# Embedding lookup, pairwise dot-product interactions, then a three-layer MLP

A Trainium2 kernel in raw Bass, and a series of changes to it. Each change is traced through the code, then its result is given.

The kernel handles B = 2048 rows as 16 tiles of 128 in GROUPS = 4 groups; F is 32, D is 16, DENSE is 16, H1 is 512 and H2 is 256. The 19 small fields (eleven of 4 SPAN-row blocks, eight of 5, so CAND = 1344) are looked up by one-hot matmuls against a table split into three bf16 parts, and the L = 13 large ones are gathered by Pool into `emb`. DVE masks and reduces the candidates and multiplies shifted copies of `emb` into the four pieces of `prod`, PE sums over D by accumulating transposes, ACT and DVE split the result into two fp32r parts in `feat`, and PE runs the three dense layers one group behind. Until the first products overwrite it, `prod` also serves as staging space for the table and the whole weights, and in the passing kernel for the flat ids. Only semaphores order the five engine streams and the DMA queues; several semaphores start with an increment that stands for buffers free at the start.

## The inputs

The reference program's inputs, by name, type and shape:

~~~text
dense_ctx: float32 [2048, 16]
ids: int32 [2048, 32]
tbl_0: float32 [1000, 16]
tbl_1: float32 [12500, 16]
tbl_2: float32 [125000, 16]
tbl_3: float32 [1000, 16]
tbl_4: float32 [1000, 16]
tbl_5: float32 [1000, 16]
tbl_6: float32 [1000, 16]
tbl_7: float32 [1000, 16]
tbl_8: float32 [1250, 16]
tbl_9: float32 [125000, 16]
tbl_10: float32 [1250, 16]
tbl_11: float32 [1250, 16]
tbl_12: float32 [12500, 16]
tbl_13: float32 [125000, 16]
tbl_14: float32 [1250, 16]
tbl_15: float32 [125000, 16]
tbl_16: float32 [125000, 16]
tbl_17: float32 [1000, 16]
tbl_18: float32 [1000, 16]
tbl_19: float32 [12500, 16]
tbl_20: float32 [1250, 16]
tbl_21: float32 [1250, 16]
tbl_22: float32 [1000, 16]
tbl_23: float32 [1250, 16]
tbl_24: float32 [12500, 16]
tbl_25: float32 [12500, 16]
tbl_26: float32 [1000, 16]
tbl_27: float32 [1250, 16]
tbl_28: float32 [12500, 16]
tbl_29: float32 [12500, 16]
tbl_30: float32 [125000, 16]
tbl_31: float32 [1000, 16]
W_top1: float32 [512, 512]
b_top1: float32 [512]
W_top2: float32 [512, 256]
b_top2: float32 [256]
W_top3: float32 [256, 1]
~~~

## The kernel

This version passes the check below.

~~~python
P = 128
SPAN = 256
MOST_ROWS = 1280
MOST_SMALL = 19
def field_order(sizes):
    small = sorted((f for f, v in enumerate(sizes) if v <= MOST_ROWS), key=lambda f: (-(-sizes[f] // SPAN), f))
    small = small[:MOST_SMALL]
    return small, [f for f in range(len(sizes)) if f not in small]
def shifted_pairs(fields):
    return [(i, (i + k) % fields) for k in range(1, fields // 2 + 1)
            for i in range(fields if 2 * k < fields else fields // 2)]
def build(nc, dense, ids_flat, ids_small, ids_large, large, tbl, widths, w1, b1, w2, b2, w3, consts, out):
    import concourse.bass as bass
    from concourse import mybir
    from contextlib import ExitStack
    fp32, fp32r, bf16, i32 = mybir.dt.float32, mybir.dt.float32r, mybir.dt.bfloat16, mybir.dt.int32
    ALU, ACT = mybir.AluOpType, mybir.ActivationFunctionType
    B, L = ids_large.shape
    S = len(widths)
    F = S + L
    D = large[0].shape[1]
    DENSE = dense.shape[1]
    H1, H2 = w2.shape
    TILES = B // P
    GT = 4
    GROUPS = TILES // GT
    GB = GT * P
    HB = 2 * P
    HALVES = B // HB
    AHEAD = GT - 1
    KEEP_AHEAD = AHEAD - 1
    NPAIR = F * (F - 1) // 2
    KT1, KT2, KT3 = (NPAIR + DENSE) // P, H1 // P, H2 // P
    WRAP = F // 2
    ROW = F * D
    SHIFTS = P // F
    CAND = sum(widths)
    HIGHS = max(widths) // D
    FEW = min(widths) // D
    N_FEW = sum(w == FEW * D for w in widths)
    COLS_FEW = N_FEW * FEW * D
    OFF = [sum(widths[:f]) for f in range(S)]
    ctx = ExitStack()
    with ctx:
        def sb(name, shape, dt=fp32):
            return ctx.enter_context(nc.sbuf_tensor(name, shape, dt))
        def pb(name, shape):
            return ctx.enter_context(nc.psum_tensor(name, shape, fp32))
        def sem(name):
            return ctx.enter_context(nc.semaphore(name))
        w1_sb = sb("w1_sb", [P, 2, KT1 * H1], fp32r)
        w2_sb = sb("w2_sb", [P, 2, KT2 * H2], fp32r)
        feat = sb("feat", [P, 2, 2, KT1, GB], fp32r)
        h1 = sb("h1", [P, 2, KT2, GB], fp32r)
        h1_whole = [sb(f"h1_whole{s}", [P, GB]) for s in range(2)]
        w3_sb = sb("w3_sb", [P, KT3])
        b1_sb = sb("b1_sb", [P, KT2])
        b2_sb = sb("b2_sb", [P, KT3])
        consts_sb = sb("consts_sb", [P, consts.shape[1]])
        ident = consts_sb[:, 0:P]
        low_no = consts_sb[:, P:P + 2]
        high_no = consts_sb[:, P + 2:P + 2 + HIGHS]
        idx = [sb(f"idx{s}", [P, L], i32) for s in range(GT)]
        emb = [sb(f"emb{s}", [P, (F + WRAP) * D]) for s in range(GT)]
        prod = sb("prod", [P, KT1, P * D])
        h2 = sb("h2", [P, KT3, GB])
        y = sb("y", [1, GB])
        dense_all = sb("dense_all", [P, TILES, DENSE])
        low_b = sb("low_b", [P, S * B // P], bf16)
        ids_s = sb("ids_s", [P, TILES, S], i32)
        mask = sb("mask", [P, TILES * S, HIGHS])
        masked = sb("masked", [P, CAND])
        low_all = sb("low_all", [P, S * HB], bf16)
        onehot = [sb(f"onehot{s}", [P, 2, S * HB], bf16) for s in range(2)]
        parts = sb("parts", [P, 3, 2 * CAND], bf16)
        prod_flat = prod[:, :, :].rearrange("p k c -> p (k c)")
        tbl_sb = prod_flat[:, 0:2 * CAND]
        W1_AT = 2 * P * D
        W2_AT = W1_AT + KT1 * H1
        IDS_AT = W2_AT + KT2 * H2
        w1_whole = prod_flat[:, W1_AT:W2_AT]
        w2_whole = prod_flat[:, W2_AT:IDS_AT]
        ids_f = prod_flat[:, IDS_AT:IDS_AT + S * B // P].bitcast(i32)
        low_dram = nc.dram_tensor("low_dram", (S * B,), bf16).ap()
        cand = pb("cand", [P, 3 * 512])
        pairsT = [pb(f"pairsT{s}", [P, KT1, P]) for s in range(2)]
        dense_ps = [pb(f"dense_ps{s}", [P, GB]) for s in range(2)]
        y_ps = pb("y_ps", [P, GB])
        prep_in = sem("prep_in")
        tbl_in = sem("tbl_in")
        weights_in = sem("weights_in")
        small_in = sem("small_in")
        dense_in = sem("dense_in")
        idx_in = [sem(f"idx_in{s}") for s in range(GT)]
        gathered = [sem(f"gathered{s}") for s in range(GT)]
        low_int = sem("low_int")
        low_ready = sem("low_ready")
        low_stored = sem("low_stored")
        low_in = sem("low_in")
        high_ready = sem("high_ready")
        part_ready = [sem(f"part_ready{k}") for k in range(2)]
        rest_ready = [sem(f"rest_ready{k}") for k in range(2)]
        onehot_ready = sem("onehot_ready")
        cand_ready = sem("cand_ready")
        mask_ready = sem("mask_ready")
        cand_used = sem("cand_used")
        kept = sem("kept")
        wrapped = sem("wrapped")
        multiplied = sem("multiplied")
        prod_used = sem("prod_used")
        tiles_started = sem("tiles_started")
        weight_part = sem("weight_part")
        dense_placed = sem("dense_placed")
        feat_first = sem("feat_first")
        feat_out = sem("feat_out")
        h1_first = sem("h1_first")
        h1_whole_out = sem("h1_whole_out")
        h1_out = sem("h1_out")
        dense_done = sem("dense_done")
        dense_out = sem("dense_out")
        y_done = sem("y_done")
        y_out = sem("y_out")
        stored = sem("stored")
        ND = KT2 + KT3
        block = ctx.enter_context(nc.Block())
        @block.sync
        def _(sp):
            idx_t = ids_large.rearrange("(t p) f -> t p f", p=P)
            sp.dma_start(ids_f, ids_flat).then_inc(prep_in, 16)
            for t in range(1, GT):
                sp.dma_start(idx[t][:, :], idx_t[t, :, :]).then_inc(idx_in[t], 16)
            sp.wait_ge(low_ready, 1)
            sp.dma_start(low_dram.rearrange("(p c) -> p c", p=P), low_b[:, :]).then_inc(low_stored, 16)
            sp.wait_ge(low_stored, 16)
            def load_low(h):
                row = low_dram[h * S * HB:(h + 1) * S * HB]
                sp.dma_start(low_all[:, :], row.partition_broadcast(P)).then_inc(low_in, 16)
            load_low(0)
            sp.dma_start(consts_sb[:, :], consts).then_inc(prep_in, 16)
            sp.dma_start(ids_s[:, :, :], ids_small.rearrange("(t p) f -> p t f", p=P)).then_inc(prep_in, 16)
            sp.dma_start(dense_all[:, :, :], dense.rearrange("(t p) f -> p t f", p=P)).then_inc(dense_in, 16)
            sp.dma_start(w1_whole.rearrange("p (k n) -> p k n", k=KT1),
                         w1.rearrange("(k p) n -> p k n", p=P)).then_inc(weights_in, 16)
            sp.dma_start(w2_whole.rearrange("p (k n) -> p k n", k=KT2),
                         w2.rearrange("(k p) n -> p k n", p=P)).then_inc(weights_in, 16)
            sp.dma_start(w3_sb[:, :], w3).then_inc(small_in, 16)
            sp.dma_start(b1_sb[:, :], b1).then_inc(small_in, 16)
            sp.dma_start(b2_sb[:, :], b2).then_inc(small_in, 16)
            for h in range(1, HALVES):
                sp.wait_ge(onehot_ready, 2 * h)
                load_low(h)
                for t in (2 * h, 2 * h + 1):
                    if t >= GT:
                        sp.wait_ge(gathered[t % GT], t // GT * 16 * L)
                        sp.dma_start(idx[t % GT][:, :], idx_t[t, :, :]).then_inc(idx_in[t % GT], 16)
            out_g = out.rearrange("(g b) o -> g o b", g=GROUPS)
            for g in range(GROUPS):
                sp.wait_ge(y_out, g + 1)
                sp.dma_start(out_g[g, :, :], y[:, :]).then_inc(stored, 16)
            sp.wait_ge(stored, GROUPS * 16 + 16)
        @block.gpsimd
        def _(pool):
            def gather(g, q):
                pool.wait_ge(multiplied, g * (GT * KT1) + KT1 * (q + 1))
                pool.wait_ge(idx_in[q], g * 16 + 16)
                pool.sem_inc(tiles_started, 1)
                for f in range(L):
                    nc.gpsimd.indirect_dma_start(
                        out=emb[q][:, (S + f) * D:(S + f + 1) * D], out_offset=None, in_=large[f],
                        in_offset=bass.IndirectOffsetOnAxis(ap=idx[q][:, f:f + 1], axis=0),
                    ).then_inc(gathered[q], 16)
            gather(0, 0)
            pool.wait_ge(weight_part, 2)
            for w, whole in ((w1_sb, w1_whole), (w2_sb, w2_whole)):
                nc.gpsimd.tensor_tensor(w[:, 1, :], whole, w[:, 0, :].bitcast(fp32), ALU.subtract).then_inc(weight_part, 1)
            for q in range(1, GT):
                gather(0, q)
            with pool.Fori(1, GROUPS) as g:
                for q in range(GT):
                    gather(g, q)
        def window(t, first, step, count, size):
            a = t[:, :]
            return bass.AP(a.tensor, a.offset + first, [list(a.ap[0]), [step, count], [1, size]])
        @block.vector
        def _(dve):
            dve.sem_inc(multiplied, GT * KT1)
            dve.wait_ge(prep_in, 16)
            nc.vector.tensor_single_scalar(ids_f, ids_f, SPAN - 1, ALU.bitwise_and).then_inc(low_int, 1)
            dve.wait_ge(low_int, 1)
            nc.vector.tensor_copy(low_b[:, :], ids_f).then_inc(low_ready, 1)
            def make_onehot(half, s):
                dve.wait_ge(low_in, half * 16 + 16)
                for k in range(2):
                    nc.vector.tensor_single_scalar(onehot[s][:, k, :], low_all[:, :], low_no[:, k:k + 1],
                                                   ALU.is_equal).then_inc(onehot_ready, 1)
            def keep(t, q):
                e = emb[q]
                kinds = [(0, N_FEW, 0, FEW), (N_FEW, S - N_FEW, COLS_FEW, HIGHS)]
                tile_mask = mask[:, :, :].rearrange("p (t f) h -> p t f h", f=S)[:, t, :, :]
                dve.wait_ge(cand_used, t + 2)
                for f0, n, c0, m in kinds:
                    last = nc.vector.tensor_tensor(
                        masked[:, c0:c0 + n * m * D].rearrange("p (f h d) -> p f h d", h=m, d=D),
                        masked[:, c0:c0 + n * m * D].rearrange("p (f h d) -> p f h d", h=m, d=D),
                        tile_mask[:, f0:f0 + n, 0:m].unsqueeze(3).to_broadcast([P, n, m, D]), ALU.mult)
                last.then_inc(mask_ready, 1)
                dve.wait_ge(mask_ready, t + 2)
                for f0, n, c0, m in kinds:
                    last = nc.vector.tensor_reduce(
                        e[:, f0 * D:(f0 + n) * D].rearrange("p (f d) -> p f d", d=D),
                        masked[:, c0:c0 + n * m * D].rearrange("p (f h d) -> p f d h", h=m, d=D),
                        mybir.AxisListType.X, ALU.add)
                last.then_inc(kept, 1)
            def multiply(t, q, k):
                e = emb[q]
                dve.wait_ge(prod_used, t * KT1 + (k + 1))
                first = (k * SHIFTS + 1) * D
                whole = SHIFTS if k < KT1 - 1 else SHIFTS - 1
                last = nc.vector.tensor_tensor(
                    prod[:, k, 0:whole * ROW].rearrange("p (k r) -> p k r", r=ROW),
                    window(e, 0, 0, whole, ROW), window(e, first, D, whole, ROW), ALU.mult)
                if whole < SHIFTS:
                    last = nc.vector.tensor_tensor(prod[:, k, whole * ROW:whole * ROW + ROW // 2],
                                                   e[:, 0:ROW // 2], e[:, ROW // 2:ROW], ALU.mult)
                last.then_inc(multiplied, 1)
            def second_feat(t, g, q):
                dve.wait_ge(feat_first, t + 1)
                at = slice(q * P, (q + 1) * P)
                nc.vector.tensor_tensor(feat[:, 1, :, :, at][:, g % 2, :, :], pairsT[q % 2][:, :, :],
                                        feat[:, 0, :, :, at][:, g % 2, :, :].bitcast(fp32), ALU.subtract).then_inc(feat_out, 1)
            def second_h1(G, n):
                dve.wait_ge(h1_first, G * KT2 + (n + 1))
                nc.vector.tensor_tensor(h1[:, 1, n, :], h1_whole[n % 2][:, :], h1[:, 0, n, :].bitcast(fp32),
                                        ALU.subtract).then_inc(h1_out, 1)
            for k in range(2):
                half = slice(k * CAND, (k + 1) * CAND)
                dve.wait_ge(part_ready[k], 1)
                nc.vector.tensor_tensor(tbl_sb[:, half], tbl_sb[:, half], parts[:, 0, half], ALU.subtract).then_inc(rest_ready[k], 1)
            for k in range(2):
                half = slice(k * CAND, (k + 1) * CAND)
                dve.wait_ge(rest_ready[k], 1)
                dve.wait_ge(part_ready[k], 2)
                nc.vector.tensor_tensor(parts[:, 2, half], tbl_sb[:, half], parts[:, 1, half], ALU.subtract).then_inc(part_ready[k], 1)
            dve.wait_ge(prep_in, 3 * 16)
            make_onehot(0, 0)
            nc.vector.tensor_single_scalar(ids_s[:, :, :], ids_s[:, :, :], SPAN.bit_length() - 1,
                                           ALU.logical_shift_right).then_inc(high_ready, 1)
            dve.wait_ge(high_ready, 1)
            nc.vector.tensor_tensor(
                mask[:, :, :], ids_s[:, :, :].rearrange("p t f -> p (t f)").unsqueeze(2).to_broadcast([P, TILES * S, HIGHS]),
                high_no.unsqueeze(1).to_broadcast([P, TILES * S, HIGHS]), ALU.is_equal).then_inc(mask_ready, 1)
            make_onehot(1, 1)
            dve.wait_ge(mask_ready, 1)
            keep(0, 0)
            def group(g, first, last):
                for q in range(GT):
                    t = g * GT + q
                    dve.wait_ge(wrapped, t + 1)
                    dve.wait_ge(gathered[q], g * (16 * L) + 16 * L)
                    multiply(t, q, 0)
                    multiply(t, q, 1)
                    if q % 2 == 0 and not last:
                        dve.wait_ge(cand_ready, t + 2)
                        make_onehot(g * 2 + (q // 2 + 2), q // 2)
                    if first and q == 0:
                        dve.wait_ge(weight_part, 4)
                    if not first and q == 2:
                        second_h1(g - 1, 0)
                        second_h1(g - 1, 1)
                    multiply(t, q, 2)
                    multiply(t, q, 3)
                    if first and q == 0:
                        nc.vector.memset(prod[:, KT1 - 1, (P - DENSE) * D:P * D], 0.0).then_inc(dense_placed, 1)
                        keep(1, 1)
                    if q:
                        second_feat(t - 1, g, q - 1)
                    elif not first:
                        second_feat(t - 1, g - 1, GT - 1)
                    if not first and q == 2:
                        second_h1(g - 1, 2)
                        second_h1(g - 1, 3)
                    if not (last and q >= 2):
                        keep(t + KEEP_AHEAD, (q + KEEP_AHEAD) % GT)
            group(0, True, False)
            with dve.Fori(1, GROUPS - 1) as g:
                group(g, False, False)
            group(GROUPS - 1, False, True)
            second_feat(TILES - 1, GROUPS - 1, GT - 1)
            for n in range(KT2):
                second_h1(GROUPS - 1, n)
        @block.tensor
        def _(pe):
            pe.sem_inc(prod_used, KT1)
            def look_up(t, q):
                pe.wait_ge(onehot_ready, t + 2 - q % 2)
                pe.wait_ge(cand_used, t + 1)
                s, c = q // 2, (q % 2) * P
                for f in range(S):
                    for k in range(2):
                        for part in range(3):
                            last = nc.tensor.matmul(
                                cand[:, OFF[f]:OFF[f] + widths[f]],
                                onehot[s][:, k, f * HB + c:f * HB + c + P],
                                parts[:, part, k * CAND + OFF[f]:k * CAND + OFF[f] + widths[f]],
                                start=(k == 0 and part == 0), stop=(k == 1 and part == 2))
                last.then_inc(cand_ready, 1)
            def transpose_and_sum(t, q):
                pe.wait_ge(feat_out, t + 1)
                for k in range(KT1):
                    if k == KT1 - 1:
                        pe.wait_ge(dense_placed, t + 2)
                    pe.wait_ge(multiplied, t * KT1 + (GT * KT1 + k + 1))
                    src = prod[:, k, :].rearrange("p (q d) -> p d q", d=D)
                    for d in range(D):
                        last = nc.tensor.matmul(pairsT[q % 2][:, k, :], src[:, d, :], ident, is_transpose=True,
                                                start=(d == 0), stop=(d == D - 1))
                    last.then_inc(prod_used, 1)
            def product(ps, w, x, n, m, kt):
                for k in range(kt):
                    for i, j in ((0, 0), (0, 1), (1, 0)):
                        last = nc.tensor.matmul(ps[:, :], w[:, i, k * n + m * P:k * n + (m + 1) * P], x(j, k),
                                                start=(k + i + j == 0), stop=(k == kt - 1 and i == 1))
                last.then_inc(dense_done, 1)
            def layer_12(G, n):
                pe.wait_ge(dense_out, G * ND + (n + 1))
                if n < KT2:
                    if n == 0:
                        pe.wait_ge(feat_out, G * GT + (GT + 2))
                    product(dense_ps[n % 2], w1_sb, lambda j, k: feat[:, j, :, k, :][:, G % 2, :], H1, n, KT1)
                else:
                    if n == KT2:
                        pe.wait_ge(h1_out, G * KT2 + (KT2 + 2))
                    product(dense_ps[n % 2], w2_sb, lambda j, k: h1[:, j, k, :], H2, n - KT2, KT2)
            def layer_3(G):
                pe.wait_ge(dense_out, G * ND + (ND + 2))
                for k in range(KT3):
                    last = nc.tensor.matmul(y_ps[0:1, :], w3_sb[:, k:k + 1], h2[:, k, :],
                                            start=(k == 0), stop=(k == KT3 - 1))
                last.then_inc(y_done, 1)
            def dense_piece(G, q):
                if q < GT - 1:
                    layer_12(G, 2 * q)
                    layer_12(G, 2 * q + 1)
                else:
                    layer_3(G)
            for k in range(2):
                pe.wait_ge(part_ready[k], 3)
            for t in range(AHEAD):
                look_up(t, t)
            pe.wait_ge(small_in, 3 * 16)
            pe.wait_ge(prep_in, 3 * 16)
            def group(g, first, last):
                for q in range(GT):
                    t = g * GT + q
                    if first and q == 0:
                        transpose_and_sum(t, q)
                        look_up(AHEAD, AHEAD)
                        pe.wait_ge(weight_part, 4)
                        continue
                    if not (last and q):
                        look_up(t + AHEAD, (q + AHEAD) % GT)
                    transpose_and_sum(t, q)
                    if not first:
                        dense_piece(g - 1, q)
            group(0, True, False)
            with pe.Fori(1, GROUPS - 1) as g:
                group(g, False, False)
            group(GROUPS - 1, False, True)
            for q in range(GT):
                dense_piece(GROUPS - 1, q)
        @block.scalar
        def _(act):
            act.sem_inc(feat_out, 2)
            act.sem_inc(cand_used, 1)
            act.sem_inc(dense_out, 2)
            act.sem_inc(h1_out, 2)
            act.sem_inc(stored, 16)
            act.dma_start(idx[0][:, :], ids_large[0:P, :]).then_inc(idx_in[0], 16)
            act.dma_start(tbl_sb, tbl).then_inc(tbl_in, 16)
            act.wait_ge(tbl_in, 16)
            for k in range(2):
                half = slice(k * CAND, (k + 1) * CAND)
                nc.scalar.copy(parts[:, 0, half], tbl_sb[:, half]).then_inc(part_ready[k], 1)
            for k in range(2):
                half = slice(k * CAND, (k + 1) * CAND)
                act.wait_ge(rest_ready[k], 1)
                nc.scalar.copy(parts[:, 1, half], tbl_sb[:, half]).then_inc(part_ready[k], 1)
            act.wait_ge(weights_in, 2 * 16)
            for w, whole in ((w1_sb, w1_whole), (w2_sb, w2_whole)):
                nc.scalar.copy(w[:, 0, :], whole).then_inc(weight_part, 1)
            def store_cand(t):
                if not (isinstance(t, int) and t == 0):
                    act.wait_ge(kept, t)
                act.wait_ge(cand_ready, t + 1)
                nc.scalar.copy(masked[:, :], cand[:, 0:CAND]).then_inc(cand_used, 1)
            def wrap(t, q):
                act.wait_ge(kept, t + 1)
                nc.scalar.copy(emb[q][:, ROW:ROW + WRAP * D], emb[q][:, 0:WRAP * D]).then_inc(wrapped, 1)
            def place_dense(t):
                act.wait_ge(prod_used, t * KT1 + KT1)
                nc.scalar.copy(prod[:, KT1 - 1, (P - DENSE) * D:P * D].rearrange("p (f d) -> p f d", d=D)[:, :, 0],
                               dense_all[:, t, :]).then_inc(dense_placed, 1)
            def first_feat(t, g, q):
                act.wait_ge(prod_used, t * KT1 + 2 * KT1)
                nc.scalar.copy(feat[:, 0, :, :, q * P:(q + 1) * P][:, g % 2, :, :], pairsT[q % 2][:, :, :]
                               ).then_inc(feat_first, 1)
            def dense_piece(G, q):
                if q < GT - 1:
                    for n in (2 * q, 2 * q + 1):
                        act.wait_ge(dense_done, G * ND + (n + 1))
                        if n < KT2:
                            act.wait_ge(h1_out, G * KT2 + (n + 1))
                            nc.scalar.activation(h1_whole[n % 2][:, :], dense_ps[n % 2][:, :], ACT.Relu,
                                                 bias=b1_sb[:, n:n + 1]).then_inc(dense_out, 1)
                            act.wait_ge(dense_out, G * ND + (n + 3))
                            nc.scalar.copy(h1[:, 0, n, :], h1_whole[n % 2][:, :]).then_inc(h1_first, 1)
                        else:
                            m = n - KT2
                            nc.scalar.activation(h2[:, m, :], dense_ps[n % 2][:, :], ACT.Relu,
                                                 bias=b2_sb[:, m:m + 1]).then_inc(dense_out, 1)
                else:
                    act.wait_ge(y_done, G + 1)
                    act.wait_ge(stored, G * 16 + 16)
                    nc.scalar.copy(y[:, :], y_ps[0:1, :]).then_inc(y_out, 1)
            store_cand(0)
            wrap(0, 0)
            store_cand(1)
            act.wait_ge(dense_in, 16)
            def group(g, first, last):
                for q in range(GT):
                    t = g * GT + q
                    if first and q == 0:
                        act.wait_ge(dense_placed, 1)
                    place_dense(t)
                    if first and q == 0:
                        wrap(1, 1)
                        store_cand(2)
                    if not (last and q >= 2):
                        wrap(t + KEEP_AHEAD, (q + KEEP_AHEAD) % GT)
                    if not (last and q):
                        store_cand(t + AHEAD)
                    first_feat(t, g, q)
                    if not first:
                        dense_piece(g - 1, q)
            act.wait_ge(small_in, 3 * 16)
            group(0, True, False)
            with act.Fori(1, GROUPS - 1) as g:
                group(g, False, False)
            group(GROUPS - 1, False, True)
            for q in range(GT):
                dense_piece(GROUPS - 1, q)
def kernel(**inputs):
    import numpy as np
    import concourse.bacc as bacc
    from concourse import mybir
    from concourse.bass_utils import run_bass_kernel_spmd as run
    ids = np.asarray(inputs["ids"])
    B, F = ids.shape
    tables = [np.asarray(inputs[f"tbl_{f}"]) for f in range(F)]
    D = tables[0].shape[1]
    small, large = field_order([t.shape[0] for t in tables])
    order = small + large
    row_of = {}
    for i in range(F - 1):
        for j in range(i + 1, F):
            row_of[i, j] = len(row_of)
    w1 = np.asarray(inputs["W_top1"])
    rows = [row_of[min(order[i], order[j]), max(order[i], order[j])] for i, j in shifted_pairs(F)]
    rows += range(len(rows), w1.shape[0])
    highs = [-(-tables[f].shape[0] // SPAN) for f in small]
    blocks = []
    for f, n in zip(small, highs):
        padded = np.zeros((n * SPAN, D), np.float32)
        padded[:tables[f].shape[0]] = tables[f]
        blocks.append(padded.reshape(n, 2, P, D).transpose(2, 1, 0, 3).reshape(P, 2, n * D))
    tbl = np.concatenate(blocks, axis=2)
    HB = 2 * P
    ids_flat = np.ascontiguousarray(ids[:, small].reshape(B // HB, HB, len(small)).transpose(0, 2, 1)).reshape(P, -1)
    consts = np.zeros((P, P + 2 + max(highs)), np.float32)
    consts[:, :P] = np.eye(P, dtype=np.float32)
    consts[:, P] = np.arange(P)
    consts[:, P + 1] = np.arange(P, 2 * P)
    consts[:, P + 2:] = np.arange(max(highs))
    b1, b2, w3 = (np.asarray(inputs[k]) for k in ("b_top1", "b_top2", "W_top3"))
    host = {
        "dense": np.asarray(inputs["dense_ctx"]),
        "ids_flat": ids_flat,
        "ids_small": np.ascontiguousarray(ids[:, small]),
        "ids_large": np.ascontiguousarray(ids[:, large]),
        "tbl": tbl.reshape(P, -1),
        "w1": np.ascontiguousarray(w1[rows]),
        "b1": np.ascontiguousarray(b1.reshape(-1, P).T),
        "w2": np.asarray(inputs["W_top2"]),
        "b2": np.ascontiguousarray(b2.reshape(-1, P).T),
        "w3": np.ascontiguousarray(w3.reshape(-1, P).T),
        "consts": consts,
    }
    names = list(host)
    for f in large:
        host[f"tbl_{f}"] = tables[f]
    nc = bacc.Bacc("TRN2", target_bir_lowering=False, num_devices=1)
    ap = {k: nc.dram_tensor(f"in_{k}", v.shape, mybir.dt.from_np(v.dtype), kind="ExternalInput").ap()
          for k, v in host.items()}
    out = nc.dram_tensor("out_y", (B, 1), mybir.dt.float32, kind="ExternalOutput").ap()
    build(nc, ap["dense"], ap["ids_flat"], ap["ids_small"], ap["ids_large"], [ap[f"tbl_{f}"] for f in large],
          ap["tbl"], [n * D for n in highs], ap["w1"], ap["b1"], ap["w2"], ap["b2"], ap["w3"], ap["consts"], out)
    r = run(nc, [{f"in_{k}": v for k, v in host.items()}], core_ids=[0])
    return r.results[0]["out_y"]
~~~

## The check

Each version is built for the chip and then run in the instruction-level simulator with its race detector on. The run must end, and the outputs must be finite and agree with the reference within bounds. A version can fail by a data race (a PSUM bank conflict among them), a semaphore race, a deadlock, NaN or inf, wrong values, a read of memory that it has not written, or a refusal by the build. The simulator fills memory that was never written with NaN and refuses most reads of bytes that still belong to an earlier tile.

## Change 1, to the kernel above

~~~diff
--- before.py
+++ after.py
@@ -75,12 +75,9 @@
         parts = sb("parts", [P, 3, 2 * CAND], bf16)
         prod_flat = prod[:, :, :].rearrange("p k c -> p (k c)")
         tbl_sb = prod_flat[:, 0:2 * CAND]
-        W1_AT = 2 * P * D
-        W2_AT = W1_AT + KT1 * H1
-        IDS_AT = W2_AT + KT2 * H2
-        w1_whole = prod_flat[:, W1_AT:W2_AT]
-        w2_whole = prod_flat[:, W2_AT:IDS_AT]
-        ids_f = prod_flat[:, IDS_AT:IDS_AT + S * B // P].bitcast(i32)
+        w1_whole = prod_flat[:, 2 * CAND:2 * CAND + KT1 * H1]
+        w2_whole = prod_flat[:, 2 * CAND + KT1 * H1:2 * CAND + KT1 * H1 + KT2 * H2]
+        ids_f = prod_flat[:, 2 * CAND + KT1 * H1 + KT2 * H2:2 * CAND + KT1 * H1 + KT2 * H2 + S * B // P].bitcast(i32)
         low_dram = nc.dram_tensor("low_dram", (S * B,), bf16).ap()
         cand = pb("cand", [P, 3 * 512])
         pairsT = [pb(f"pairsT{s}", [P, KT1, P]) for s in range(2)]
~~~

The change places w1_whole, w2_whole and ids_f directly behind tbl_sb in prod_flat, at offsets counted from 2 * CAND instead of 2 * P * D. Two things are to be checked: whether w1_whole lies clear of every prod column that multiply writes before DVE's wait for weight_part at 4, and whether ids_f overlaps no staged buffer that is live at the same time.

`w1_whole` now covers flat columns 2 * CAND = 2688 to 4736. One `prod` piece is P * D = 2048 columns, so `multiply(0, 0, 1)` writes columns 2048 to 4096, and 1408 of them hold first-layer weights. In `group(0, True, False)` that call stands before `dve.wait_ge(weight_part, 4)`. Before it in `group` stand the waits for `wrapped` at 1, `gathered[0]` at 16 * L, and `prod_used` at 1 and 2, which PE's opening increment of KT1 = 4 already meets; DVE's earlier waits are on DMAs, ACT and its own work.

`wrapped` follows ACT's weight copies in ACT's FIFO stream, so ACT's reads are covered. `gathered[0]` comes from `gather(0, 0)`, which Pool issues before `pool.wait_ge(weight_part, 2)` and its subtract on `w1_whole`. Nothing orders that Pool read before the DVE write: a race on `prod`, in which products can replace weights the subtract still needs.

The second place holds. `w2_whole` takes 4736 to 5760 and `ids_f` the 304 columns from 5760, clear of `tbl_sb`. DVE overwrites piece 2, columns 4096 to 6144, only after the wait for 4 and after its own `tensor_copy` of `ids_f`.

Verdict: it fails with a data race.

Result: the version failed with a data race.

~~~text
RaceCondition: Single-core race (core 0)
WRITE(prod) without proper synchronization with prior op READ(prod) which is Pool instruction #19, but this WRITE is only synchronized with Pool instructions through #4.
Prior Instruction I-160 :  PL TensorTensor wait:S[weight_part]>=2 out=[dt.float32r@w1_sb_set+2048:[[4096, 128], [1, 2048]]] in=[dt.float32@prod_set+2688:[[8192, 128], [1, 2048]], dt.float32@w1_sb_set:[[4096, 128], [1, 2048]]] op=AluOpType.subtract  update:S[weight_part]++1
Current Instruction I-512 : DVE TensorTensor wait:S[prod_used]>=2 out=[dt.float32@prod_set+2048:[[8192, 128], [1, 2048]]] in=[dt.float32@emb0_set:[[768, 128], [0, 4], [1, 512]], dt.float32@emb0_set+80:[[768, 128], [16, 4], [1, 512]]] op=AluOpType.mult  update:S[multiplied]++1
~~~

## Change 2, to the kernel above

~~~diff
--- before.py
+++ after.py
@@ -1,7 +1,7 @@
 P = 128
 SPAN = 256
 MOST_ROWS = 1280
-MOST_SMALL = 19
+MOST_SMALL = 18
 def field_order(sizes):
     small = sorted((f for f, v in enumerate(sizes) if v <= MOST_ROWS), key=lambda f: (-(-sizes[f] // SPAN), f))
     small = small[:MOST_SMALL]
@@ -64,8 +64,9 @@
         emb = [sb(f"emb{s}", [P, (F + WRAP) * D]) for s in range(GT)]
         prod = sb("prod", [P, KT1, P * D])
         h2 = sb("h2", [P, KT3, GB])
-        y = sb("y", [1, GB])
+        y_all = sb("y_all", [1, B])
         dense_all = sb("dense_all", [P, TILES, DENSE])
+        ids_f = sb("ids_f", [P, S * B // P], i32)
         low_b = sb("low_b", [P, S * B // P], bf16)
         ids_s = sb("ids_s", [P, TILES, S], i32)
         mask = sb("mask", [P, TILES * S, HIGHS])
@@ -75,12 +76,9 @@
         parts = sb("parts", [P, 3, 2 * CAND], bf16)
         prod_flat = prod[:, :, :].rearrange("p k c -> p (k c)")
         tbl_sb = prod_flat[:, 0:2 * CAND]
-        W1_AT = 2 * P * D
-        W2_AT = W1_AT + KT1 * H1
-        IDS_AT = W2_AT + KT2 * H2
-        w1_whole = prod_flat[:, W1_AT:W2_AT]
-        w2_whole = prod_flat[:, W2_AT:IDS_AT]
-        ids_f = prod_flat[:, IDS_AT:IDS_AT + S * B // P].bitcast(i32)
+        rest = prod_flat[:, 2 * CAND:4 * CAND]
+        w1_whole = prod_flat[:, 4 * CAND:4 * CAND + KT1 * H1]
+        w2_whole = prod_flat[:, 4 * CAND + KT1 * H1:4 * CAND + KT1 * H1 + KT2 * H2]
         low_dram = nc.dram_tensor("low_dram", (S * B,), bf16).ap()
         cand = pb("cand", [P, 3 * 512])
         pairsT = [pb(f"pairsT{s}", [P, KT1, P]) for s in range(2)]
@@ -120,13 +118,14 @@
         dense_out = sem("dense_out")
         y_done = sem("y_done")
         y_out = sem("y_out")
-        stored = sem("stored")
+        stored = [sem(f"stored{s}") for s in range(2)]
         ND = KT2 + KT3
         block = ctx.enter_context(nc.Block())
         @block.sync
         def _(sp):
             idx_t = ids_large.rearrange("(t p) f -> t p f", p=P)
-            sp.dma_start(ids_f, ids_flat).then_inc(prep_in, 16)
+            sp.dma_start(idx[0][:, :], idx_t[0, :, :]).then_inc(idx_in[0], 16)
+            sp.dma_start(ids_f[:, :], ids_flat).then_inc(prep_in, 16)
             for t in range(1, GT):
                 sp.dma_start(idx[t][:, :], idx_t[t, :, :]).then_inc(idx_in[t], 16)
             sp.wait_ge(low_ready, 1)
@@ -156,8 +155,9 @@
             out_g = out.rearrange("(g b) o -> g o b", g=GROUPS)
             for g in range(GROUPS):
                 sp.wait_ge(y_out, g + 1)
-                sp.dma_start(out_g[g, :, :], y[:, :]).then_inc(stored, 16)
-            sp.wait_ge(stored, GROUPS * 16 + 16)
+                sp.dma_start(out_g[g, :, :], y_all[0:1, g * GB:(g + 1) * GB]).then_inc(stored[g % 2], 16)
+            for s in range(2):
+                sp.wait_ge(stored[s], GROUPS // 2 * 16)
         @block.gpsimd
         def _(pool):
             def gather(g, q):
@@ -185,9 +185,9 @@
         def _(dve):
             dve.sem_inc(multiplied, GT * KT1)
             dve.wait_ge(prep_in, 16)
-            nc.vector.tensor_single_scalar(ids_f, ids_f, SPAN - 1, ALU.bitwise_and).then_inc(low_int, 1)
+            nc.vector.tensor_single_scalar(ids_f[:, :], ids_f[:, :], SPAN - 1, ALU.bitwise_and).then_inc(low_int, 1)
             dve.wait_ge(low_int, 1)
-            nc.vector.tensor_copy(low_b[:, :], ids_f).then_inc(low_ready, 1)
+            nc.vector.tensor_copy(low_b[:, :], ids_f[:, :]).then_inc(low_ready, 1)
             def make_onehot(half, s):
                 dve.wait_ge(low_in, half * 16 + 16)
                 for k in range(2):
@@ -235,12 +235,12 @@
             for k in range(2):
                 half = slice(k * CAND, (k + 1) * CAND)
                 dve.wait_ge(part_ready[k], 1)
-                nc.vector.tensor_tensor(tbl_sb[:, half], tbl_sb[:, half], parts[:, 0, half], ALU.subtract).then_inc(rest_ready[k], 1)
+                nc.vector.tensor_tensor(rest[:, half], tbl_sb[:, half], parts[:, 0, half], ALU.subtract).then_inc(rest_ready[k], 1)
             for k in range(2):
                 half = slice(k * CAND, (k + 1) * CAND)
                 dve.wait_ge(rest_ready[k], 1)
                 dve.wait_ge(part_ready[k], 2)
-                nc.vector.tensor_tensor(parts[:, 2, half], tbl_sb[:, half], parts[:, 1, half], ALU.subtract).then_inc(part_ready[k], 1)
+                nc.vector.tensor_tensor(parts[:, 2, half], rest[:, half], parts[:, 1, half], ALU.subtract).then_inc(part_ready[k], 1)
             dve.wait_ge(prep_in, 3 * 16)
             make_onehot(0, 0)
             nc.vector.tensor_single_scalar(ids_s[:, :, :], ids_s[:, :, :], SPAN.bit_length() - 1,
@@ -374,8 +374,6 @@
             act.sem_inc(cand_used, 1)
             act.sem_inc(dense_out, 2)
             act.sem_inc(h1_out, 2)
-            act.sem_inc(stored, 16)
-            act.dma_start(idx[0][:, :], ids_large[0:P, :]).then_inc(idx_in[0], 16)
             act.dma_start(tbl_sb, tbl).then_inc(tbl_in, 16)
             act.wait_ge(tbl_in, 16)
             for k in range(2):
@@ -384,7 +382,7 @@
             for k in range(2):
                 half = slice(k * CAND, (k + 1) * CAND)
                 act.wait_ge(rest_ready[k], 1)
-                nc.scalar.copy(parts[:, 1, half], tbl_sb[:, half]).then_inc(part_ready[k], 1)
+                nc.scalar.copy(parts[:, 1, half], rest[:, half]).then_inc(part_ready[k], 1)
             act.wait_ge(weights_in, 2 * 16)
             for w, whole in ((w1_sb, w1_whole), (w2_sb, w2_whole)):
                 nc.scalar.copy(w[:, 0, :], whole).then_inc(weight_part, 1)
@@ -420,8 +418,7 @@
                                                  bias=b2_sb[:, m:m + 1]).then_inc(dense_out, 1)
                 else:
                     act.wait_ge(y_done, G + 1)
-                    act.wait_ge(stored, G * 16 + 16)
-                    nc.scalar.copy(y[:, :], y_ps[0:1, :]).then_inc(y_out, 1)
+                    nc.scalar.copy(y_all[0:1, bass.ts(G, GB)], y_ps[0:1, :]).then_inc(y_out, 1)
             store_cand(0)
             wrap(0, 0)
             store_cand(1)
~~~

The change keeps eighteen small fields, gives ids_f and the table remainder their own space, moves the staged weights, collects outputs in y_all with two stored semaphores, and loads idx[0] from the sync queue. Two things are to be checked: whether all SBUF buffers together fit in a partition, and whether w1_whole lies clear of the prod columns that multiply writes before weight_part reaches 4.

Independent of S, a partition holds `w1_sb` 16384 bytes, `w2_sb` 8192, `feat` 32768, `h1` 16384, `h1_whole` 4096, `emb` 12288, `prod` 32768, `h2` 4096, `y_all` 8192, `dense_all` 1024 and 572 of constants: 136764. With S = 18 and CAND = 1264 come `onehot` 36864, `parts` 15168, `low_all` 9216, `mask` 5760, `masked` 5056 and 3104 of ids: 75168. The total of 211932 is inside the about 208 KiB that the Trainium skill's page "SBUF — State Buffer" leaves after the DMA scratch.

`w1_whole` covers columns 5056 to 7104, and `w2_whole` ends at 8128 of 8192. `multiply(t, q, 0)` and `multiply(t, q, 1)` end at 4096, so no weight is touched before `weight_part` reaches 4. They do overwrite `rest`, which starts at 2528. Its last readers are ACT's copies, covered by `part_ready[k]` at 2, and DVE's own earlier subtract.

Each `stored[s]` gets two DMAs of 16, equal to GROUPS // 2 * 16 = 32, and each group owns its columns of `y_all`. `idx[0]` has one opening load, since ACT's is removed.

Verdict: it passes the check.

Result: the version passed the check.

## Change 3, to the kernel above

~~~diff
--- before.py
+++ after.py
@@ -374,7 +374,6 @@
             act.sem_inc(cand_used, 1)
             act.sem_inc(dense_out, 2)
             act.sem_inc(h1_out, 2)
-            act.sem_inc(stored, 16)
             act.dma_start(idx[0][:, :], ids_large[0:P, :]).then_inc(idx_in[0], 16)
             act.dma_start(tbl_sb, tbl).then_inc(tbl_in, 16)
             act.wait_ge(tbl_in, 16)
~~~

The change removes the scalar engine's initial increment of stored by 16, leaving the output DMAs as that semaphore's only source. Two things are to be checked: whether the wait for stored at G * 16 + 16 in dense_piece can be met before the copy into y for each group, and whether the sync engine's final wait for GROUPS * 16 + 16 equals the total that stored reaches.

With the line gone, `stored` rises only through the sync queue's output DMAs, 16 per group. In ACT's `dense_piece(G, q)` at q = 3, `act.wait_ge(stored, G * 16 + 16)` stands before the copy into `y`, and only that copy raises `y_out`. For G = 0 the wait asks for 16 while `stored` is 0. The DMA that would add the first 16 stands behind `sp.wait_ge(y_out, g + 1)` with g = 0, so it needs the copy that ACT is holding back. ACT waits for SP and SP waits for ACT.

ACT arrives there at q = 3 of its first loop pass, in `dense_piece(g - 1, q)`. It never calls `place_dense` for the next group, so PE stops at `pe.wait_ge(dense_placed, t + 2)`, `prod_used` stops rising, and DVE and then Pool park behind it.

SP's final wait is a second fault: GROUPS * 16 + 16 = 80, while four DMAs supply 64. SP does not get that far, because its first output DMA never starts.

Verdict: it deadlocks.

Result: the version deadlocked.

~~~text
DeadlockException: Deadlock detected!
simulate(): machine quiescent with 8 timeline(s) still parked — deadlock:
  Core 0: ACT waits for SP, SP waits for ACT.
  The program has branches, so an instruction said to be still to come may never run.
  Core 0: ACT is stuck at I-3844 (TensorCopy, kernel.py:423): stored (Sem142) is 0 and must be >= 16. SP I-107 (DMACopy, kernel.py:159) would add 16, but SP is stuck at it; 3 more instructions would add to it.
  Core 0: SP is stuck at I-107 (DMACopy, kernel.py:159): y_out (Sem141) is 0 and must be >= 1. ACT I-3844 (TensorCopy, kernel.py:423) would add 1, but ACT is stuck at it; 2 more instructions would add to it.
[cut]
~~~
